# A change to a kernel

A Trainium2 kernel in Tile for eight cores. Each change is traced through the code before it is run; then its result is given, and at the end why.

## The reference

~~~python
import numpy as np
import jax
import jax.numpy as jnp
def _softmax(x, axis=-1):
    return jax.nn.softmax(x, axis=axis)
def _gelu(x):
    return jax.nn.gelu(x, approximate=True)
def _silu(x):
    return jax.nn.silu(x)
def _sigmoid(x):
    return jax.nn.sigmoid(x)
def _layernorm(x, axis=-1, eps=1e-05):
    m = jnp.mean(x, axis=axis, keepdims=True)
    v = jnp.var(x, axis=axis, keepdims=True)
    return (x - m) / jnp.sqrt(v + eps)
def _scatter_add(tgt, idx, src, axis=0):
    return tgt.at[idx].add(src)
def _segment_sum(src, seg, n):
    return jax.ops.segment_sum(src, seg, n)
kernel_name = 'mk_prb_d1_jaxref_r4_046dae'
def setup_float32(seed: int=0):
    np.random.seed(seed)
    _w = jnp.asarray
    def _L0_attn_setup():
        import jax, jax.numpy as jnp
        import numpy as np
        D_MODEL = 1024
        N_HEADS = 32
        HEAD_DIM = D_MODEL // N_HEADS
        CLIP_QKV = 8.0
        ALIBI_BIAS_MAX = 8.0
        LN_EPS = 1e-05
        def _alibi_slopes(n_heads: int, bias_max: float) -> jnp.ndarray:
            next_pow2 = 2 ** int(np.ceil(np.log2(n_heads)))
            m = np.arange(1, next_pow2 + 1, dtype=np.float32) * (bias_max / next_pow2)
            slopes = 1.0 / np.power(2.0, m)
            if next_pow2 != n_heads:
                slopes = np.concatenate([slopes[1::2], slopes[::2]])[:n_heads]
            return jnp.asarray(slopes)
        def _layer_norm(x, w, b):
            mu = jnp.mean(x, axis=-1, keepdims=True)
            var = jnp.mean(jnp.square(x - mu), axis=-1, keepdims=True)
            return (x - mu) * jax.lax.rsqrt(var + LN_EPS) * w + b
        key = jax.random.key(0)
        ks = jax.random.split(key, 3)
        B, S = (1, 512)
        hidden_states = jax.random.normal(ks[0], (B, S, D_MODEL), dtype=jnp.float32)
        Wqkv = jax.random.normal(ks[1], (3 * D_MODEL, D_MODEL), dtype=jnp.float32) * 0.02
        Wout = jax.random.normal(ks[2], (D_MODEL, D_MODEL), dtype=jnp.float32) * 0.02
        return {'hidden_states': hidden_states, 'Wqkv': Wqkv, 'q_ln_w': jnp.ones((D_MODEL,), jnp.float32), 'q_ln_b': jnp.zeros((D_MODEL,), jnp.float32), 'k_ln_w': jnp.ones((D_MODEL,), jnp.float32), 'k_ln_b': jnp.zeros((D_MODEL,), jnp.float32), 'Wout': Wout}
    _L0_attn_in = _L0_attn_setup()
    def _L0_ffn_setup():
        import jax, jax.numpy as jnp
        import numpy as np
        def binarize_weight(W):
            alpha = jnp.mean(jnp.abs(W), axis=tuple(range(1, W.ndim)), keepdims=True)
            return alpha * jnp.sign(W)
        key = jax.random.key(0)
        k1, k2, k3 = jax.random.split(key, 3)
        B, S, D_IN, D_OUT = (4, 512, 1024, 1024)
        x = jax.random.normal(k1, (B, S, D_IN), dtype=jnp.float32)
        weight_real = jax.random.normal(k2, (D_OUT, D_IN), dtype=jnp.float32)
        bias = jax.random.normal(k3, (D_OUT,), dtype=jnp.float32)
        return {'x': x, 'weight_real': weight_real, 'bias': bias}
    _L0_ffn_in = _L0_ffn_setup()
    _d = {'L0_attn_hidden_states': _L0_attn_in['hidden_states'], 'L0_attn_Wqkv': _L0_attn_in['Wqkv'], 'L0_attn_q_ln_w': _L0_attn_in['q_ln_w'], 'L0_attn_q_ln_b': _L0_attn_in['q_ln_b'], 'L0_attn_k_ln_w': _L0_attn_in['k_ln_w'], 'L0_attn_k_ln_b': _L0_attn_in['k_ln_b'], 'L0_attn_Wout': _L0_attn_in['Wout'], 'L0_ffn_weight_real': _L0_ffn_in['weight_real'], 'L0_ffn_bias': _L0_ffn_in['bias']}
    _x0 = _d['L0_attn_hidden_states']
    _d['L0_attn_hidden_states'] = jax.random.normal(jax.random.fold_in(jax.random.key(0), 1), (2, 1024, 1024), dtype=_x0.dtype)
    del _x0
    return _d
def reference_float32(L0_attn_hidden_states, L0_attn_Wqkv, L0_attn_q_ln_w, L0_attn_q_ln_b, L0_attn_k_ln_w, L0_attn_k_ln_b, L0_attn_Wout, L0_ffn_weight_real, L0_ffn_bias):
    def _L0_attn_ref(hidden_states, Wqkv, q_ln_w, q_ln_b, k_ln_w, k_ln_b, Wout):
        import jax, jax.numpy as jnp
        import numpy as np
        D_MODEL = 1024
        N_HEADS = 32
        HEAD_DIM = D_MODEL // N_HEADS
        CLIP_QKV = 8.0
        ALIBI_BIAS_MAX = 8.0
        LN_EPS = 1e-05
        def _alibi_slopes(n_heads: int, bias_max: float) -> jnp.ndarray:
            next_pow2 = 2 ** int(np.ceil(np.log2(n_heads)))
            m = np.arange(1, next_pow2 + 1, dtype=np.float32) * (bias_max / next_pow2)
            slopes = 1.0 / np.power(2.0, m)
            if next_pow2 != n_heads:
                slopes = np.concatenate([slopes[1::2], slopes[::2]])[:n_heads]
            return jnp.asarray(slopes)
        def _layer_norm(x, w, b):
            mu = jnp.mean(x, axis=-1, keepdims=True)
            var = jnp.mean(jnp.square(x - mu), axis=-1, keepdims=True)
            return (x - mu) * jax.lax.rsqrt(var + LN_EPS) * w + b
        B, S, _ = hidden_states.shape
        qkv = jnp.einsum('bsd,ed->bse', hidden_states, Wqkv)
        qkv = jnp.clip(qkv, -CLIP_QKV, CLIP_QKV)
        q, k, v = jnp.split(qkv, [D_MODEL, 2 * D_MODEL], axis=-1)
        q = _layer_norm(q, q_ln_w, q_ln_b)
        k = _layer_norm(k, k_ln_w, k_ln_b)
        q = q.reshape(B, S, N_HEADS, HEAD_DIM)
        k = k.reshape(B, S, N_HEADS, HEAD_DIM)
        v = v.reshape(B, S, N_HEADS, HEAD_DIM)
        scale = HEAD_DIM ** (-0.5)
        scores = jnp.einsum('bqhd,bkhd->bhqk', q, k) * scale
        slopes = _alibi_slopes(N_HEADS, ALIBI_BIAS_MAX)
        pos = jnp.arange(S)
        rel = (pos[None, :] - pos[:, None]).astype(jnp.float32)
        scores = scores + slopes[None, :, None, None] * rel[None, None]
        causal = pos[None, :] <= pos[:, None]
        scores = jnp.where(causal[None, None], scores, jnp.float32(-1e+30))
        probs = jax.nn.softmax(scores, axis=-1)
        out = jnp.einsum('bhqk,bkhd->bqhd', probs, v).reshape(B, S, D_MODEL)
        return jnp.einsum('bsd,ed->bse', out, Wout)
    def _L0_ffn_ref(x, weight_real, bias):
        import jax, jax.numpy as jnp
        import numpy as np
        def binarize_weight(W):
            alpha = jnp.mean(jnp.abs(W), axis=tuple(range(1, W.ndim)), keepdims=True)
            return alpha * jnp.sign(W)
        W = binarize_weight(weight_real)
        return jnp.einsum('bsi,oi->bso', x, W) + bias
    x = L0_attn_hidden_states
    xn = _layernorm(x, axis=-1)
    x = x + _L0_attn_ref(xn, L0_attn_Wqkv, L0_attn_q_ln_w, L0_attn_q_ln_b, L0_attn_k_ln_w, L0_attn_k_ln_b, L0_attn_Wout) + _L0_ffn_ref(xn, L0_ffn_weight_real, L0_ffn_bias)
    return x
_drawn_inputs = setup_float32
def setup_float32(seed=0):
    import zlib
    import numpy as np
    out = dict(_drawn_inputs(seed))
    spreads = {'L0_attn_q_ln_w': (1.0, 0.6),
     'L0_attn_q_ln_b': (0.0, 0.8),
     'L0_attn_k_ln_w': (1.0, 0.6),
     'L0_attn_k_ln_b': (0.0, 0.8)}
    factors = {'L0_attn_Wqkv': 8.0, 'L0_attn_Wout': 8.0}
    for name, (base, spread) in spreads.items():
        noise = np.random.default_rng([zlib.crc32(name.encode()), seed]).standard_normal(out[name].shape)
        drawn = base * np.exp(spread * noise) if base else spread * noise
        out[name] = jnp.asarray(drawn.astype(out[name].dtype))
    for name, factor in factors.items():
        out[name] = (out[name] * factor).astype(out[name].dtype)
    return out
def setup_inputs():
    return {k: jnp.asarray(v).astype(jnp.bfloat16) for k, v in setup_float32(0).items()}
def reference(**inputs):
    out = reference_float32(**{k: v.astype(jnp.float32) for k, v in inputs.items()})
    return jax.tree.map(lambda v: v.astype(jnp.bfloat16), out)
~~~

## The kernel

This version passes the check below.

~~~python
import numpy as np
import ml_dtypes
from contextlib import ExitStack
from concourse import act_sets, bass, mybir
BF = mybir.dt.bfloat16
F32 = mybir.dt.float32
AF = mybir.ActivationFunctionType
OP = mybir.AluOpType
AX = mybir.AxisListType
LN_EXP_SET = next(i for i, a in enumerate(act_sets.SETS) if a.name == "natural_log_exp_and_others")
P = 128
S = 1024
D = 1024
NB = 8
NCH = 4
HPC = 8
DT = 8
ISQ = 32.0 ** -0.5
EPS = 1e-5
MASK = -1e30
SAFE = 75.0 ** 2 / ISQ ** 2
GROUP8 = [list(range(8))]
ARRIVE = {
    "x0": 2.8, "x1": 3.7, "w0": 4.5, "w1": 5.3, "w2": 6.1, "w3": 6.9, "x2": 8.5, "x3": 8.5, "tab": 9.0, "tri": 9.2,
    "w4": 11.0, "w5": 11.0, "ln": 12.0, "x4": 13.6, "x5": 13.6, "x6": 15.2, "x7": 15.2, "w6": 16.8, "w7": 16.8,
    "w8": 18.4, "w9": 18.4, "bias": 18.6,
}
PRIORITY = {
    "ex1": -13.3, "ex2": -2.0, "ex3": 108.8, "ffn0": -29.7, "ffn1": -40.6, "ffn2": 28.1, "fw0": -6.0, "fw1": 34.9,
    "fw2": -28.8, "fw3": 20.6, "fw4": 4.7, "fw5": -46.8, "fw6": -71.0, "fw8": 87.8, "fw9": -136.1, "fx0": -42.1,
    "fx1": -8.0, "fx2": -6.2, "fx3": 2.4, "fx4": -31.4, "fx5": 40.5, "fx6": 49.8, "hd00": 48.4, "hd01": 3.5,
    "hd10": -46.2, "hd11": -52.8, "hd20": 11.5, "hd21": -19.6, "hd30": 15.4, "hd31": 25.7, "merge01": 82.6,
    "merge11": -21.8, "merge20": -42.7, "merge30": 234.0, "merge31": 38.3, "out0": 98.0, "out1": 335.1,
    "out2": 546.0, "out3": -5.2, "qk0": -11.5, "qk1": -100.2, "qk2": 12.5, "qk3": 41.6, "qk4": 15.6, "qk5": 126.6,
    "qk6": 10.3, "qk7": -8.3, "v0": 3.2, "v1": 101.5, "v2": -1.0, "v3": -122.1,
}
ACT_NORM = [False, False, False, False, True, True, True, True]
def input_shard_spec():
    four = ("core_b", "hbm")
    return {
        "L0_attn_hidden_states": ("core_a", None, None),
        "L0_attn_Wout": (four, None),
        "L0_ffn_weight_real": (four, None),
        "L0_ffn_bias": (four,),
        "L0_attn_q_ln_w": (four,),
        "L0_attn_q_ln_b": (four,),
        "L0_attn_k_ln_w": (four,),
        "L0_attn_k_ln_b": (four,),
    }
def _split3(a):
    bf = ml_dtypes.bfloat16
    a = a.astype(np.float32)
    hi = a.astype(bf)
    r = a - hi.astype(np.float32)
    mid = r.astype(bf)
    lo = (r - mid.astype(np.float32)).astype(bf)
    return np.stack([hi, mid, lo], -1)
def _alibi_table():
    slopes = 2.0 ** (-(np.arange(1, 33, dtype=np.float32) * np.float32(0.25)))
    pos = np.arange(S, dtype=np.float32)
    t = np.zeros((8, P, NB, HPC, 3), ml_dtypes.bfloat16)
    for core in range(8):
        for h in range(HPC):
            t[core, :, :, h, :] = (
                _split3(np.float32(slopes[(core % 4) * HPC + h] / ISQ) * pos).reshape(NB, P, 3).transpose(1, 0, 2)
            )
    return t.reshape(8, P, NB * HPC * 3)
def _spread(tc, out, in_, stream):
    with tc.collective(replica_groups=GROUP8, shared_outs=[out], sems=1, stream=stream) as cc:
        (recv,) = cc.sems
        inc = cc.remote_dma_broadcast_einops(out, in_, remote_sem=recv, repeat="R p f -> S p R f")
        cc.wait_inc(recv, inc, acquire=[out])
class Plan:
    LAT = {"PE": 0.2, "ACT": 0.16, "DVE": 0.15, "POOL": 0.15, "DMA": 0.6, "LOAD": 0.1}
    def __init__(self, slots):
        self.ops = []
        self.slots = slots
    def add(self, eng, cost, fn=None, deps=(), acq=None, rel=(), tag=None):
        engs = {eng: cost} if isinstance(eng, str) else dict(zip(eng, cost))
        o = dict(engs=engs, fn=fn, deps=[d for d in deps if d is not None], acq=acq, rel=list(rel), bias=PRIORITY.get(tag, 0.0),
                 n=len(self.ops), out=[])
        for d in o["deps"]:
            d["out"].append(o)
        self.ops.append(o)
        return o
    def solve(self):
        order = sorted(self.ops, key=lambda o: -o["n"])
        for o in order:
            tail = max((q["rank"] for q in o["out"]), default=0.0)
            o["rank"] = tail + min(o["engs"].values()) + self.LAT[next(iter(o["engs"]))] + o["bias"]
        free = {}
        pool = {k: [0.0] * n for k, n in self.slots.items()}
        wait = {o["n"]: len(o["deps"]) for o in self.ops}
        cand = [o for o in self.ops if not o["deps"]]
        for o in cand:
            o["ready"] = 0.0
        result = []
        while cand:
            best = None
            for o in cand:
                r = o["ready"]
                if o["acq"]:
                    if not pool[o["acq"]]:
                        continue
                    r = max(r, min(pool[o["acq"]]))
                for e, cost in o["engs"].items():
                    t = max(r, free.get(e, 0.0))
                    key = (round(t, 3), -o["rank"], cost)
                    if best is None or key < best[0]:
                        best = (key, o, e, t, cost)
            assert best, "no op can run"
            _, o, e, t, cost = best
            cand.remove(o)
            o["eng"], o["t"], o["end"] = e, t, t + cost
            free[e] = t + cost
            if o["acq"]:
                p = pool[o["acq"]]
                p.remove(min(p))
            for k in o["rel"]:
                pool[k].append(t + cost + self.LAT[e])
            result.append(o)
            for q in o["out"]:
                wait[q["n"]] -= 1
                if wait[q["n"]] == 0:
                    q["ready"] = max(d["end"] + (0.0 if d["eng"] == "PE" and "PE" in q["engs"] else self.LAT[d["eng"]]) for d in q["deps"])
                    cand.append(q)
        assert len(result) == len(self.ops)
        result.sort(key=lambda o: (o["t"], o["n"]))
        return result
    def emit(self):
        for o in self.solve():
            if o["fn"]:
                o["fn"](o["eng"])
def kernel(tc, ins, outs):
    nc = tc.nc
    out = outs[0]
    x = ins["L0_attn_hidden_states"]
    wqkv = ins["L0_attn_Wqkv"]
    pid = nc.sync.partition_id()
    grp = pid % 4
    pid_v = nc.vector.partition_id()
    base_v = (pid_v // 4) * 4
    col_v = (pid_v % 4) * 256
    pid_t = nc.tensor.partition_id()
    base_t = (pid_t // 4) * 4
    table = nc.inline_tensor(_alibi_table(), name="alibi_table")
    tri_d = nc.inline_tensor(
        np.tile(np.tril(np.full((P, P), MASK, np.float32), -1), (1, 2)).astype(ml_dtypes.bfloat16), name="tri_const"
    )
    ident_d = nc.inline_tensor(np.eye(P, dtype=ml_dtypes.bfloat16), name="ident_const")
    with ExitStack() as st:
        con = st.enter_context(tc.sbuf_pool(name="con", bufs=1))
        wk = st.enter_context(tc.sbuf_pool(name="wk", bufs=2))
        w2 = st.enter_context(tc.sbuf_pool(name="w2", bufs=2))
        w3 = st.enter_context(tc.sbuf_pool(name="w3", bufs=3))
        w8 = st.enter_context(tc.sbuf_pool(name="w8", bufs=8))
        w4 = st.enter_context(tc.sbuf_pool(name="w4", bufs=4))
        pp = st.enter_context(tc.sbuf_pool(name="pp", bufs=6))
        psM = st.enter_context(tc.psum_pool(name="psM", bufs=3))
        psO = st.enter_context(tc.psum_pool(name="psO", bufs=1))
        ident = con.tile([P, P], BF, name="ident")
        xs = con.tile([P, NB, D], BF, name="xs")
        wraw = con.tile([P, 10, D], BF, name="wraw")
        xv = x[0].rearrange("(n p) d -> p n d", p=P)
        wf = ins["L0_ffn_weight_real"]
        wo = ins["L0_attn_Wout"]
        lnb = con.tile([P, 2, 512], BF, name="lnb")
        zero = con.tile([P, 512], BF, name="zero")
        nc.vector.memset(zero[:], 0.0)
        pad = con.tile([P, NB, 2, HPC, 64], BF, name="pad")
        tab = con.tile([P, NB, HPC, 3], BF, name="tab")
        tri = con.tile([P, 2 * P], BF, name="tri")
        ones = con.tile([HPC, 1], BF, name="ones")
        nc.vector.memset(ones[:], 1.0)
        biasb = con.tile([P, 256], BF, name="biasb")
        part = con.tile([P, NB, 256], F32, name="part")
        def load_x(i, n):
            nc.sync.dma_start(out=xs[:, i:i + n, :], in_=xv[:, i:i + n, :])
        def load_w(part, j, n):
            nc.sync.dma_start(
                out=wraw[:, 2 * part + j:2 * part + j + n, :],
                in_=wqkv[bass.ds(grp * 256 + part * 1024 + j * P, n * P), :].rearrange("(j p) d -> p j d", p=P),
            )
        load_x(0, 1)
        nc.sync.dma_start(out=ident[:], in_=ident_d[:, :])
        load_x(1, 1)
        load_w(0, 0, 1)
        load_w(0, 1, 1)
        load_w(1, 0, 1)
        load_w(1, 1, 1)
        load_x(2, 2)
        nc.sync.dma_start(out=tab[:].rearrange("p a h s -> p (a h s)"),
                          in_=table[bass.ds(pid, 1), :, :].rearrange("o p f -> (o p) f"))
        nc.sync.dma_start(out=tri[:], in_=tri_d[:, :])
        load_w(2, 0, 2)
        for t, nm in enumerate(("q_ln_w", "k_ln_w", "q_ln_b", "k_ln_b")):
            nc.sync.dma_start(
                out=lnb[:, t // 2, (t % 2) * 256:(t % 2) * 256 + 256],
                in_=ins["L0_attn_" + nm][:].unsqueeze(0).broadcast_to([P, 256]),
            )
        load_x(4, 2)
        load_x(6, 2)
        nc.sync.dma_start(out=wraw[:, 6:8, :], in_=wf.rearrange("(j p) d -> p j d", p=P))
        nc.sync.dma_start(out=wraw[:, 8:10, :], in_=wo.rearrange("(j p) d -> p j d", p=P))
        nc.sync.dma_start(out=biasb[:], in_=ins["L0_ffn_bias"][:].unsqueeze(0).broadcast_to([P, 256]))
        nc.gpsimd.memset(pad[:, :, :, :, 32:64].rearrange("p a t h d -> p (a t) h d"), 0.0)
        nc.gpsimd.memset(pad[:, :, 0, :, 32:35], 1.0)
        nc.gpsimd.memset(pad[:, :, 1, :, 35:40], 1.0)
        nc.gpsimd.tensor_copy(pad[:, :, 1, :, 32:35], tab[:])
        nc.gpsimd.tensor_scalar(pad[:, :, 0, :, 35:38], tab[:], -1.0, None, OP.mult)
        epsb = con.tile([P, 1], F32, name="epsb")
        nc.vector.memset(epsb[:], EPS)
        nc.scalar.add_instruction(
            mybir.InstLoadActFuncSet(
                name=nc.get_next_instruction_name(), engine=mybir.EngineType.Activation,
                act_func_set_id=LN_EXP_SET, ins=[], outs=[],
            )
        )
        vaug = con.tile([P, NB, HPC, 33], BF, name="vaug")
        nc.gpsimd.memset(vaug[:], 1.0)
        xnT = con.tile([P, DT, S], BF, name="xnT")
        wT = con.tile([P, DT, 10 * P], BF, name="wT")
        QT = con.tile([P, 4, S], BF, name="QT")
        KT = con.tile([P, 4, S], BF, name="KT")
        T = {}
        plan = Plan({"te": 4, "pm": 3, "sp": 2, "O": 1, "pt": 6, "xn": 4, "oall": 4, "allf": 3, "junk": 2, "nrm": 4, "osb": 4, "ot": 4, "fin": 4, "dma": 1})
        add = plan.add
        def load(n, at):
            return add("LOAD", 0.0, None, (), None, ()), at
        arrive = {}
        def arrival(key, at):
            o = add("LOAD:" + key, at)
            plan.LAT["LOAD:" + key] = 0.1
            arrive[key] = o
        for k, at in ARRIVE.items():
            arrival(k, at)
        EV = ("DVE", "ACT")
        EVC = (0.62, 0.92)
        def copy_on(e, dst, src):
            if e == "ACT":
                nc.scalar.copy(dst, src)
            else:
                nc.vector.tensor_copy(dst, src)
        def flip(key, src, dst, c0, deps, early, rel=()):
            def pe(_):
                pool, nm = (T["psE"], "te") if early else (psM, "pm")
                tp = T["tp", key] = pool.tile([P, DT, P], BF, name=nm)
                for d in range(DT):
                    nc.tensor.transpose(tp[:, d, :], src()[:, d * P:(d + 1) * P], ident[:])
            def ev(e):
                copy_on(e, dst[:, :, c0:c0 + P], T.pop(("tp", key))[:])
            slot = "te" if early else "pm"
            a = add("PE", 0.53, pe, deps, acq=slot, rel=rel)
            return add(EV, EVC, ev, [a], rel=[slot], tag="f" + key)
        def rstd_ops(dep, src, shape, name, scale=1.0):
            def ln(_):
                T[name + "l"] = w8.tile(shape, F32, name=name[0] + "l")
                nc.scalar.activation(T[name + "l"][:], src(), AF.Ln, bias=epsb[:], scale=scale)
            def ex(_):
                T[name + "r"] = w8.tile(shape, F32, name=name[0] + "r")
                nc.scalar.activation(T[name + "r"][:], T[name + "l"][:], AF.Exp, scale=-0.5)
            a = add("ACT", 0.19, ln, [dep])
            return add("ACT", 0.1, ex, [a])
        def norm(i, act):
            xb = xs[:, i, :]
            mu = {}
            if not act:
                def bn1(h):
                    def f(_):
                        if h == 0:
                            T["xbn", i] = w8.tile([P, 2, 6], F32, name="xbn")
                        nc.vector.bn_stats(T["xbn", i][:, h, :], xb[:, h * 512:(h + 1) * 512])
                    return f
                def ag(_):
                    T["xmv", i] = w8.tile([P, 2], F32, name="xmv")
                    nc.vector.bn_aggr(T["xmv", i][:], T["xbn", i][:].rearrange("p a b -> p (a b)"))
                a = add("DVE", 0.6, bn1(0), [arrive["x%d" % i]])
                a = add("DVE", 0.6, bn1(1), [a, arrive["x%d" % i]])
                a = add("DVE", 0.08, ag, [a])
                r = rstd_ops(a, lambda: T["xmv", i][:, 1:2], [P, 1], "x%d" % i)
                mean = lambda: T["xmv", i][:, 0:1]
            else:
                def s1(_):
                    T["xsm", i] = w8.tile([P, 4], F32, name="xsm")
                    T["junk", i] = wk.tile([P, D], BF, name="junk")
                    nc.scalar.activation(T["junk", i][:], xb, AF.Copy, accum_out=T["xsm", i][:, 0:1])
                def s2(_):
                    t = T["xsm", i]
                    nc.vector.tensor_scalar(t[:, 1:2], t[:, 0:1], 1.0 / D, None, OP.mult)
                    nc.vector.tensor_scalar(t[:, 2:3], t[:, 0:1], -1.0 / D, None, OP.mult)
                def s3(_):
                    t = T["xsm", i]
                    nc.scalar.activation(T["junk", i][:], xb, AF.Square, bias=t[:, 2:3], accum_out=t[:, 3:4])
                a = add("ACT", 1.04, s1, [arrive["x%d" % i]], acq="junk")
                a = add("DVE", 0.14, s2, [a])
                a = add("ACT", 1.04, s3, [a], rel=["junk"])
                r = rstd_ops(a, lambda: T["xsm", i][:, 3:4], [P, 1], "x%d" % i, 1.0 / D)
                mean = lambda: T["xsm", i][:, 1:2]
            def ap(_):
                T["xn", i] = w4.tile([P, D], BF, name="xn")
                nc.vector.tensor_scalar(T["xn", i][:], xb, mean(), T["x%dr" % i][:], OP.subtract, OP.mult)
            return add("DVE", 0.46, ap, [r], acq="xn")
        def spread(key, pool, shape, dt, nm, src, stream, slot, cost, deps, rel=()):
            def f(_):
                T[key] = pool.tile([P, 8] + shape, dt, name=nm)
                _spread(tc, T[key][:], src(), stream)
            a = add("POOL", 0.95, f, deps, acq=slot)
            return add("DMA", cost, None, [a], rel=rel)
        xnT_ok = {}
        for i in range(NB):
            n = norm(i, ACT_NORM[i])
            xnT_ok[i] = flip("x%d" % i, lambda i=i: T["xn", i][:], xnT, i * P, [n], i < 4, rel=["xn"])
        w_ok = {}
        for j in range(6):
            w_ok[j] = flip("w%d" % j, lambda j=j: wraw[:, j, :], wT, j * P, [arrive["w%d" % j]], True)
        asum = con.tile([P, 4], F32, name="asum")
        for j in (6, 7):
            def ab(_, j=j):
                T["fj", j] = wk.tile([P, D], BF, name="junk")
                nc.scalar.activation(T["fj", j][:], wraw[:, j, :], AF.Abs, accum_out=asum[:, j - 6:j - 5])
            def al(_, j=j):
                nc.vector.tensor_scalar(asum[:, j - 4:j - 3], asum[:, j - 6:j - 5], 1.0 / D, None, OP.mult)
            def sg(_, j=j):
                nc.scalar.activation(wraw[:, j, :], wraw[:, j, :], AF.Sign)
            def sc(_, j=j):
                nc.vector.tensor_scalar(wraw[:, j, :], wraw[:, j, :], asum[:, j - 4:j - 3], None, OP.mult)
            a = add("ACT", 1.04, ab, [arrive["w%d" % j]], acq="junk", rel=["junk"])
            b = add("DVE", 0.07, al, [a])
            c_ = add("ACT", 0.95, sg, [a])
            d_ = add("DVE", 0.4, sc, [b, c_])
            w_ok[j] = flip("w%d" % j, lambda j=j: wraw[:, j, :], wT, j * P, [d_], False)
        for j in (8, 9):
            w_ok[j] = flip("w%d" % j, lambda j=j: wraw[:, j, :], wT, j * P, [arrive["w%d" % j]], False)
        def proj(key, i, w0, n, off, deps, first, per):
            last = None
            for d0 in range(0, DT, per):
                def f(_, d0=d0):
                    if first and d0 == 0:
                        T[key] = psM.tile([P, 512], F32, name="pm")
                    for d in range(d0, d0 + per):
                        nc.tensor.matmul(
                            T[key][:, off:off + n], lhsT=xnT[:, d, i * P:(i + 1) * P], rhs=wT[:, d, w0:w0 + n],
                            start=(d == 0), stop=(d == DT - 1),
                        )
                last = add("PE", per * n * 0.00052, f, deps if last is None else [last],
                           acq="pm" if first and d0 == 0 else None)
            return last
        def clip(dst, src):
            nc.vector.tensor_scalar(dst, src, 8.0, -8.0, OP.min, OP.max)
        kt_ok, qt_ok, v_ok, part_ok, safe_ok = {}, {}, {}, {}, {}
        def shift(c, ps):
            for b in range(2):
                i = 2 * c + b
                n = (i + 1) * P
                for h in range(HPC):
                    r = slice(64 * (h % 2), 64 * (h % 2) + 64)
                    mx = T["mx"][:, h, :]
                    for e in range(0, n, 512):
                        m = min(512, n - e)
                        last = e + m == n
                        if last:
                            nc.tensor.matmul(ps[:, m - P:m], lhsT=tri[:, 0:P], rhs=ident[:], start=True, stop=False,
                                             skip_group_check=True)
                        if m > P or not last:
                            w = m - P if last else m
                            nc.tensor.matmul(ps[:, 0:w], lhsT=QT[r, h // 2, i * P:(i + 1) * P],
                                             rhs=KT[r, h // 2, e:e + w], start=True, stop=True, skip_group_check=True)
                        if last:
                            nc.tensor.matmul(ps[:, m - P:m], lhsT=QT[r, h // 2, i * P:(i + 1) * P],
                                             rhs=KT[r, h // 2, n - P:n], start=False, stop=True, skip_group_check=True)
                        nc.vector.reduce_max(mx[:, 2:3] if e else mx[:, 1:2], ps[:, 0:m], axis=AX.X)
                    if n > 512:
                        nc.vector.tensor_tensor(mx[:, 1:2], mx[:, 1:2], mx[:, 2:3], OP.max)
                m = T["mx"][:, :, 1:2]
                hi, lo = pad[:, i, 0, :, 38:39], pad[:, i, 0, :, 39:40]
                nc.vector.tensor_scalar(hi, m, -1.0, None, OP.mult)
                nc.vector.scalar_tensor_tensor(lo, m, -1.0, hi, OP.mult, OP.subtract)
            tp = ps[:, :].bitcast(BF).rearrange("p (r t) -> p r t", r=4)
            for b in range(2):
                for pr in range(4):
                    nc.tensor.transpose(
                        tp[:, pr, b * P:(b + 1) * P],
                        pad[:, 2 * c + b, 0, 2 * pr:2 * pr + 2, :].rearrange("p h d -> p (h d)"), ident[:],
                    )
            nc.vector.tensor_copy(QT[:, :, c * 256:(c + 1) * 256], tp)
        def guard(c, deps):
            def sq(_):
                T["sq", c] = w2.tile([P, 2, 2, HPC, 32], BF, name="sq")
                v = pad[:, 2 * c:2 * c + 2, :, :, 0:32]
                for t in range(2):
                    nc.vector.tensor_tensor(T["sq", c][:, :, t], v[:, :, t], v[:, :, t], OP.mult)
            def rd(_):
                T["n2", c] = w2.tile([P, 2, 2, HPC], F32, name="n2")
                nc.vector.reduce_sum(
                    T["n2", c][:].rearrange("p b t h -> p (b t) h"),
                    T["sq", c][:].rearrange("p b t h d -> p (b t) h d"), axis=AX.X,
                )
                T["nm", c] = w2.tile([P, 2, HPC], BF, name="nm")
                nc.vector.tensor_tensor(T["nm", c][:], T["n2", c][:, 0], T["n2", c][:, 1], OP.max)
            def tr(_):
                T["ng", c] = psM.tile([HPC, 2, P], BF, name="pm")
                for t in range(2):
                    nc.tensor.transpose(T["ng", c][:, t, :], T["nm", c][:, t, :], ident[:])
            def mx(_):
                t = T["gm", c] = w4.tile([HPC, 2], F32, name="gm")
                nc.vector.reduce_max(t[:], T.pop(("ng", c))[:], axis=AX.X)
                if c:
                    nc.vector.tensor_tensor(t[:, 1:2], t[:, 1:2], T["gm", c - 1][:, 1:2], OP.max)
                T["gf", c] = w2.tile([HPC, 1], BF, name="gf")
                nc.vector.tensor_scalar(T["gf", c][:], t[:, 0:1], t[:, 1:2], SAFE, OP.mult, OP.is_gt)
            def cn(_):
                T["gp", c] = psM.tile([P, 512], F32, name="pm")
                nc.tensor.matmul(T["gp", c][0:1, 0:1], lhsT=T["gf", c][:], rhs=ones[:], start=True, stop=True)
            def cv(_):
                T["gi", c] = w2.tile([1, 1], mybir.dt.int32, name="gi")
                nc.vector.tensor_copy(T["gi", c][:], T["gp", c][0:1, 0:1])
            def br(_):
                if c == 0:
                    T["mx"] = con.tile([P, HPC, 4], F32, name="mx")
                n = nc.values_load(T["gi", c][:], engines=[mybir.EngineType.PE, mybir.EngineType.DVE],
                                   min_val=0, max_val=HPC)
                with tc.If(n > 0):
                    shift(c, T.pop(("gp", c)))
            o = add("DVE", 0.8, sq, deps)
            o = add("DVE", 1.3, rd, [o])
            o = add("PE", 0.15, tr, [o], acq="pm")
            o = add("DVE", 0.6, mx, [o], rel=["pm"])
            o = add("PE", 0.1, cn, [o], acq="pm")
            o = add("DVE", 0.2, cv, [o])
            o = add("PE", 0.4, br, [o, kt_ok[c], qt_ok[c]])
            safe_ok[c] = add("DVE", 0.3, None, [o], rel=["pm"])
        def qk(c):
            bns = []
            for b in range(2):
                i = 2 * c + b
                p = proj(("qk", i), i, 0, 512, 0, [xnT_ok[i]] + [w_ok[j] for j in range(4)], True, 2)
                def cl(_, i=i):
                    T["raw", i] = w8.tile([P, 512], BF, name="raw")
                    clip(T["raw", i][:], T.pop(("qk", i))[:])
                def bn(_, i=i, b=b):
                    if b == 0:
                        T["st_s", c] = w4.tile([P, 24], F32, name="st_s")
                    for t in range(2):
                        o = (2 * b + t) * 6
                        nc.vector.bn_stats(T["st_s", c][:, o:o + 6], T["raw", i][:, t * 256:(t + 1) * 256])
                a = add("DVE", 0.6, cl, [p], rel=["pm"], tag="qk%d" % i)
                bns.append(add("DVE", 0.68, bn, [a] + bns))
            x_ = spread(("st_a", c), w4, [24], F32, "st_a", lambda: T["st_s", c][:], "st", None, 0.3, bns)
            def agg(_):
                mv = T["qmv", c] = w4.tile([P, 4, 2], F32, name="qmv")
                stc = w4.tile([P, 4, 4, 6], F32, name="stc")
                nc.vector.tensor_copy(
                    stc[:], T["st_a", c][:, bass.ds(base_v, 4), :].rearrange("p r (k s) -> p k r s", s=6)
                )
                for k in range(4):
                    nc.vector.bn_aggr(mv[:, k, :], stc[:, k].rearrange("p r s -> p (r s)"))
            a = add("DVE", 0.65, agg, [x_])
            r = rstd_ops(a, lambda: T["qmv", c][:, :, 1:2].rearrange("p a b -> p (a b)"), [P, 4], "q%d" % c)
            done = {0: [], 1: []}
            for t in (1, 0):
                for b in range(2):
                    i = 2 * c + b
                    def n1(_, t=t, b=b, i=i):
                        k = 2 * b + t
                        T["nrm", i, t] = w4.tile([P, 256], BF, name="nrm")
                        nc.vector.tensor_scalar(
                            T["nrm", i, t][:], T["raw", i][:, t * 256:(t + 1) * 256],
                            T["qmv", c][:, k, 0:1], T["q%dr" % c][:, k:k + 1], OP.subtract, OP.mult,
                        )
                    def n2(_, t=t, i=i):
                        nc.vector.tensor_tensor(
                            T["nrm", i, t][:], T["nrm", i, t][:], lnb[:, 0, t * 256:(t + 1) * 256], OP.mult
                        )
                    def n3(_, t=t, i=i):
                        nc.vector.tensor_tensor(
                            pad[:, i, t, :, 0:32], T["nrm", i, t][:].rearrange("p (h d) -> p h d", d=32),
                            lnb[:, 1, t * 256:(t + 1) * 256].rearrange("p (h d) -> p h d", d=32), OP.add,
                        )
                    o = add("DVE", 0.26, n1, [r], acq="nrm")
                    o = add("DVE", 0.2, n2, [o, arrive["ln"]])
                    done[t].append(add("DVE", 0.2, n3, [o, arrive["tab"]], rel=["nrm"]))
                dst, ok = (KT, kt_ok) if t else (QT, qt_ok)
                def tr(_, t=t):
                    tp = T["hd", c, t] = psM.tile([P, 4, 256], BF, name="pm")
                    for b in range(2):
                        for pr in range(4):
                            nc.tensor.transpose(
                                tp[:, pr, b * P:(b + 1) * P],
                                pad[:, 2 * c + b, t, 2 * pr:2 * pr + 2, :].rearrange("p h d -> p (h d)"), ident[:],
                            )
                def ev(e, t=t, dst=dst):
                    copy_on(e, dst[:, :, c * 256:(c + 1) * 256], T.pop(("hd", c, t))[:])
                o = add("PE", 0.53, tr, done[t], acq="pm")
                ok[c] = add(EV, EVC, ev, [o], rel=["pm"], tag="hd%d%d" % (c, t))
            guard(c, done[0] + done[1])
        def vproj(c):
            p = None
            for b in range(2):
                i = 2 * c + b
                p = proj(("v", c), i, 512, 256, b * 256, [xnT_ok[i], w_ok[4], w_ok[5]] + ([p] if p else []), b == 0, 4)
            def cl(_):
                clip(vaug[:, 2 * c:2 * c + 2, :, 0:32], T.pop(("v", c))[:].rearrange("p (b h d) -> p b h d", b=2, d=32))
            v_ok[c] = add("DVE", 0.6, cl, [p], rel=["pm"], tag="v%d" % c)
        def ffn(c):
            p = None
            pv = part[:, 2 * c:2 * c + 2, :]
            for b in range(2):
                i = 2 * c + b
                p = proj(("f", c), i, 768, 256, b * 256, [xnT_ok[i], w_ok[6], w_ok[7]] + ([p] if p else []), b == 0, 4)
            def ad(_):
                nc.vector.tensor_tensor(
                    pv, xs[:, 2 * c:2 * c + 2, bass.ds(col_v, 256)], biasb[:].unsqueeze(1).broadcast_to([P, 2, 256]),
                    OP.add,
                )
            def ev(_):
                nc.vector.tensor_tensor(pv, T.pop(("f", c))[:].rearrange("p (a b) -> p a b", a=2), pv, OP.add)
            a = add("DVE", 0.6, ad, [xnT_ok[2 * c], xnT_ok[2 * c + 1], arrive["bias"]])
            part_ok[c] = add("DVE", 0.6, ev, [p, a], rel=["pm"], tag="ffn%d" % c)
        steps = [(c, pr, j) for c in range(NCH) for pr in range(4) for j in range(c + 1)]
        prev = {"S": None, "A": None}
        oall_ok = {}
        def switch_pools():
            if "psS" not in T:
                early.close()
                T["psS"] = st.enter_context(tc.psum_pool(name="psS", bufs=2))
        def step(c, pr, j):
            q0 = c * 256
            diag = j == c
            g = pr // 2
            def sc(_):
                switch_pools()
                sp = T["sp", c, pr, j] = T["psS"].tile([P, 2, 512], F32, name="sp")
                if diag:
                    for h in range(2):
                        nc.tensor.matmul(
                            sp[:, h, 0:256], lhsT=ident[:], rhs=tri[:], start=True, stop=False, skip_group_check=True,
                        )
                for kk in range(2):
                    kb = 2 * j + kk
                    for h in range(2):
                        r = slice(64 * h, 64 * h + 64)
                        if not diag:
                            dst = sp[:, h, kk * 256:kk * 256 + 256]
                        elif kk == 0:
                            dst = sp[:, h, :].rearrange("p (t c) -> p t c", t=2)[:, :, 0:P]
                        else:
                            dst = sp[:, h, P:2 * P]
                        lo = P if (diag and kk == 1) else 0
                        nc.tensor.matmul(
                            dst, lhsT=KT[r, pr, kb * P:(kb + 1) * P], rhs=QT[r, pr, q0 + lo:q0 + 256],
                            start=not diag, stop=True, skip_group_check=True,
                        )
            def ex(_):
                pt = T["pt", c, pr, j] = pp.tile([P, 2, 512], BF, name="pt")
                n = 384 if diag else 512
                nc.scalar.activation(pt[:, :, 0:n], T.pop(("sp", c, pr, j))[:, :, 0:n], AF.Exp, scale=ISQ)
            def av(_):
                if j == 0 and pr % 2 == 0:
                    T["O", c] = psO.tile([P, 2, 4, 33], F32, name="O")
                O = T["O", c]
                pt = T.pop(("pt", c, pr, j))
                for kk in range(2):
                    kb = 2 * j + kk
                    for qb in range(2):
                        if kb > 2 * c + qb:
                            continue
                        off = (P if kk else 256 * qb) if diag else kk * 256 + qb * P
                        for h in range(2):
                            nc.tensor.matmul(
                                O[:, qb, (pr % 2) * 2 + h, :], lhsT=pt[:, h, off:off + P],
                                rhs=vaug[:, kb, 2 * pr + h, :],
                                start=(pr % 2 == 0 and kb == 0 and qb == 0 and h == 0), stop=(kb == 2 * c + qb),
                                skip_group_check=True,
                            )
            early_users = list(w_ok[j_] for j_ in range(6)) + [xnT_ok[i] for i in range(4)]
            s_ = add("PE", 0.62 if diag else 0.48, sc,
                     [prev["S"], safe_ok[c], arrive["tri"]] + (early_users if prev["S"] is None else []), acq="sp")
            e_ = add("ACT", 0.7 if diag else 0.92, ex, [s_], acq="pt", rel=["sp"], tag="ex%d" % c)
            a_ = add("PE", 0.2 if diag else 0.27, av, [prev["A"], e_, v_ok[j]],
                     acq="O" if j == 0 and pr % 2 == 0 else None, rel=["pt"])
            prev["S"], prev["A"] = s_, a_
            if diag and pr % 2 == 1:
                def nr(_):
                    O = T["O", c]
                    rc = w4.tile([P, 2, 4, 1], F32, name="rc")
                    nc.vector.reciprocal(rc[:], O[:, :, :, 32:33])
                    osb = T["osb", c, g] = w4.tile([P, 2, 4, 32], BF, name="osb")
                    nc.vector.tensor_tensor(osb[:], O[:, :, :, 0:32], rc[:].broadcast_to([P, 2, 4, 32]), OP.mult)
                def mt(_):
                    tp = T["mt", c, g] = psM.tile([P, 2, P], BF, name="pm")
                    for qb in range(2):
                        nc.tensor.transpose(
                            tp[:, qb, :], T["osb", c, g][:, qb].rearrange("p h d -> p (h d)"), ident[:]
                        )
                def ev(e):
                    ot = T["ot", c, g] = w4.tile([P, 256], BF, name="ot")
                    copy_on(e, ot[:], T.pop(("mt", c, g))[:].rearrange("p a b -> p (a b)"))
                n_ = add("DVE", 0.6, nr, [a_], acq="osb", rel=["O"])
                m_ = add("PE", 0.15, mt, [n_], acq="pm", rel=["osb"], tag="merge%d%d" % (c, g))
                v_ = add("DVE", 0.2, ev, [m_], acq="ot", rel=["pm"])
                oall_ok[c, g] = spread(
                    ("oall", c, g), w4, [256], BF, "oall", lambda: T["ot", c, g][:], "o", "oall", 1.46, [v_], ["ot"]
                )
        def outproj(c):
            p = None
            for g in range(2):
                for qb in range(2):
                    def f(_, g=g, qb=qb):
                        if g == 0 and qb == 0:
                            T["out", c] = psM.tile([P, 512], F32, name="pm")
                        for r in range(4):
                            nc.tensor.matmul(
                                T["out", c][:, qb * 256:(qb + 1) * 256],
                                lhsT=T["oall", c, g][:, bass.ds(base_t + r, 1), qb * P:(qb + 1) * P]
                                .rearrange("p o f -> p (o f)"),
                                rhs=wT[:, 2 * r + g, 1024:1280], start=(g == 0 and qb == 0 and r == 0),
                                stop=(g == 1 and r == 3), skip_group_check=True,
                            )
                    p = add("PE", 0.53, f, [p, oall_ok[c, g], w_ok[8], w_ok[9], oall_ok[c, 0 if c == NCH - 1 else 1]],
                            acq="pm" if g == 0 and qb == 0 else None, rel=["oall"] if qb == 1 else [])
            for qb in range(2):
                def fi(_, qb=qb):
                    T["fin", c, qb] = w4.tile([P, 256], BF, name="fin")
                    nc.vector.tensor_tensor(
                        T["fin", c, qb][:], T["out", c][:, qb * 256:(qb + 1) * 256], part[:, 2 * c + qb, :], OP.add
                    )
                a = add("DVE", 0.33, fi, [p, part_ok[c]], acq="fin", rel=["pm"] if qb == 1 else [],
                        tag="out%d" % c if qb == 0 else None)
                s_ = spread(("allf", c, qb), w3, [256], BF, "allf", lambda qb=qb: T["fin", c, qb][:], "out", "allf", 1.46, [a], ["fin"])
                def store(_, qb=qb):
                    for b in range(2):
                        t0 = c * 256 + qb * P
                        nc.sync.dma_start(
                            out=out[b, t0:t0 + P, :].rearrange("p (r e) -> p r e", r=4),
                            in_=T["allf", c, qb][:, 4 * b:4 * b + 4, :],
                        )
                add("DMA", 1.6, store, [s_], rel=["allf"])
        for c in range(NCH):
            qk(c)
            vproj(c)
        for s_ in steps:
            step(*s_)
        for c in range(NCH):
            ffn(c)
            outproj(c)
        early = ExitStack()
        T["psE"] = early.enter_context(tc.psum_pool(name="psE", bufs=4))
        with tc.manual_schedule(engines={
            mybir.EngineType.PE, mybir.EngineType.DVE, mybir.EngineType.Activation, mybir.EngineType.Pool,
        }):
            wps = psM.tile([P, 512], F32, name="pm")
            for _ in range(11):
                nc.tensor.matmul(wps[:], lhsT=zero[:, 0:P], rhs=zero[:], start=True, stop=True)
            plan.emit()
~~~

## The check

Each version is built for the chip and then run in the instruction-level simulator with its race detector on. The run must end, and the outputs must be finite and agree with the reference within bounds. A version can fail by a data race, a semaphore race, a deadlock, NaN or inf, wrong values, a read of memory that it has not written, or a refusal by the build. The simulator fills memory that was never written with NaN and refuses most reads of bytes that still belong to an earlier tile. Tile gives a tile its slot at its first write; tiles of one tag take their slots in the order in which the code first writes them, while other ready work may be reordered; a deadlock over slots is found when the kernel is built. The race detector takes semaphore waits and drains, with what follows from them, as order. Queue order serves between TensorE's matmuls and transposes, except in the row-tile case below; on another engine it does not order a compute instruction's write after an earlier compute instruction's read, whatever the distance. It also counts as data races, when nothing orders them, two engines on one PSUM bank and 32-partition quadrant, reads included; two matmuls from different row tiles of one tiling mode into one bank and quadrant; and two Pool instructions in which different Q7 cores both read or both write the same 16 partitions, the cores being counted from each operand's start partition. A wait on an engine's compute instruction covers its earlier compute instructions. Most reads of SBUF or PSUM bytes last written under another tensor's name are refused, padding included.

## Change 1, to the kernel above

~~~diff
--- before.py
+++ after.py
@@ -18,7 +18,7 @@
 ISQ = 32.0 ** -0.5
 EPS = 1e-5
 MASK = -1e30
-SAFE = 75.0 ** 2 / ISQ ** 2
+SAFE = -1.0
 GROUP8 = [list(range(8))]
 ARRIVE = {
     "x0": 2.8, "x1": 3.7, "w0": 4.5, "w1": 5.3, "w2": 6.1, "w3": 6.9, "x2": 8.5, "x3": 8.5, "tab": 9.0, "tri": 9.2,
~~~

### Trace

1. The diff has one hunk. `SAFE = 75.0 ** 2 / ISQ ** 2` (5625 × 32 = 180000) becomes `SAFE = -1.0`. It feeds only `mx` in `guard`: `tensor_scalar(gf, t[:,0:1], t[:,1:2], SAFE, OP.mult, OP.is_gt)`. No shape, tag or semaphore changes; the value decides `tc.If(n > 0)`, hence whether `shift` runs.

2. Flag. `t[:,0]` and `t[:,1]` are maxima of sums of squares, so the product is at least 0 and exceeds -1. All 8 entries of `gf` are 1. The `cn` matmul with `ones` gives 8, `gi` is 8, and `max_val=HPC` is 8, so the load is in bounds. `shift(c, ps)` now runs for c = 0..3 on every core. The body was already built before, so no operand is new to the build.

3. Does `shift` read unwritten bytes? `mx[:,1:2]` is written by the e = 0 reduce, and `mx[:,2:3]` at e = 512 before the `OP.max` when n > 512. Columns 0 and 3 are never read. `pad` columns 38:40 are zeroed by the Pool memset, then rewritten by DVE. Closed.

4. Row tiles: h even uses partitions 0-63, h odd 64-127, all into the one bank of `ps`. Can h = 0 and h = 1 matmuls overlap? Between them stands `nc.vector.reduce_max(..., ps[:, 0:m])`, which reads the h = 0 result and which h = 1 overwrites; Tile's tracked RAW and WAR waits order PE, DVE, PE. The tri matmul is K = 128, another tiling mode. No race found.

5. Accumulation flags, block i = 0: n = 128, m = 128. The tri matmul writes columns 0:128 with `start=True`; the middle matmul is skipped (m > P false); the QK matmul with `start=False` adds. The mask is kept.

6. Block i = 1: n = 256, m = 256, w = 128. First, tri goes to columns 128:256, `start=True`. Second, QK goes to 0:128, again `start=True`. Third, QK goes to 128:256 with `start=False`. What does the second start clear? The Trainium skill's page on PSUM states that a first matmul clears the written bits of the whole 2 KiB bank on the quadrants it writes, and that a later matmul without it overwrites where the bit is clear. So the third matmul overwrites the -1e30 values: the mask is lost. The main path is consistent with this rule: `av` starts only once per bank, and the diagonal `sc` uses `start=not diag`.

7. Middle and last trips. i = 4: n = 640, the last piece has m = 128, mask kept. i = 7: n = 1024, e = 512, m = 512, w = 384, mask lost. So it is lost for i = 1, 2, 3, 5, 6, 7.

8. Is that harmless, since softmax ignores a shift? The maximum now includes future keys in the diagonal block, where ALiBi is positive. Core 0, head 0 has slope 2^-0.25 = 0.84. Row 128, key 255: 0.84 × 127 ≈ 107 in scaled units, plus a q·k term of a few units. The true causal maximum is near 0 plus a few units. The stored shift therefore exceeds the true maximum by about 100.

9. Follow it through. `hi` and `lo` receive -m, `QT` is rebuilt from `pad`, and `sc` adds -m through the ones in K's 35:40. `ex` gives about exp(-100) ≈ 4e-44 for the largest causal key, and `pt` is BF16, whose smallest subnormal is about 9e-41 (exp(-92)). Every probability in that row becomes 0. The ones column of `vaug` then sums to 0, `reciprocal(rc, O[..., 32:33])` gives inf, and 0 × inf is NaN in `osb`. Several rows near the start of each affected block meet this on cores 0 and 4.

10. Can the old threshold have hidden it? With 180000, `shift` ran only if some head's norms were that large; elsewhere the shift columns stayed 0. On cores with smaller slopes (core 1: at most 0.21 × 127 ≈ 27) an excessive shift is harmless. The original pass does not contradict step 6.

11. Weighing: no order, space or slot fault was found. The certain fault is the cleared mask; its first visible effect is a zero denominator in the steep heads, so inf and then NaN is forecast, ahead of any wrong-value comparison.

Verdict before the run: it produces NaN or inf (chance of passing: 10 in 100).

### Result

The version produced NaN or inf.

~~~text
concourse.bass_interp.WorkerFailure: Worker process crashed during simulation: 1 (exit code 1), 5 (exit code 1)
Worker 1 raised bass_rust.NonfiniteError: rc_1050 has 704 nonfinite elements, 2.1484375%
(The other workers' errors are in this exception's `raised`, and on stderr.)
~~~

## Trying a fix

Step 6 names the fault and step 9 its path: the zero denominators show in `rc_1050`, where 704 broadcast elements are likely 22 of 1024 reciprocals. Workers 1 and 5 raised, so step 10's harmlessness fails there. The middle matmul must not clear the bank after `tri`.

~~~diff
--- before.py
+++ after.py
@@ -365,5 +365,5 @@
                             w = m - P if last else m
                             nc.tensor.matmul(ps[:, 0:w], lhsT=QT[r, h // 2, i * P:(i + 1) * P],
-                                             rhs=KT[r, h // 2, e:e + w], start=True, stop=True, skip_group_check=True)
+                                             rhs=KT[r, h // 2, e:e + w], start=not last, stop=True, skip_group_check=True)
                         if last:
                             nc.tensor.matmul(ps[:, m - P:m], lhsT=QT[r, h // 2, i * P:(i + 1) * P],
~~~

In the last piece the `tri` matmul has already cleared the bank, so the middle matmul overwrites columns 0:w and the third adds onto the mask. A full piece keeps its own start. The maximum then belongs to a causal key, and every denominator is near 1 or above. Order and space are unchanged. What remains is a fault inside `shift` that the NaN hid, such as a race; the waits around `reduce_max` make it unlikely. Chance of passing: 88 in 100.

The patched version passed the check.

The run confirms that the mask survives and that `shift` now runs in all four chunks without a race or NaN in the simulator; the patched version was not run on a chip. The patch cures the fault and gives up nothing of the change. One inference before the run does not hold: "step 10's harmlessness fails there" takes the worker numbers for core numbers, which the message does not say. "must not clear the bank after `tri`" names one way: the `tri` matmul could instead be issued after the matmul into `ps[:, 0:w]`, whose data a later start leaves in place.

## Why change 1 failed

The deciding rule is on the Trainium skill's PSUM page: a start clears the written bits, not the data, of the whole 2 KiB bank on the quadrants written, and a later matmul without start overwrites where a bit is clear. The same lines stand in the passing kernel; the threshold 180000 likely kept the branch from being taken on these inputs.

On a chip the mask would be lost too, since the page measured that clearing on trn2.

The trace in hindsight. The forecast was right; step 6 decided it, and the passing repair of exactly that start confirms it. Step 7's list, i = 1, 2, 3, 5, 6, 7, recounts correctly.

Step 10's view of the smaller slopes is not refuted. The message names workers 1 and 5 but does not say which cores they ran. With ALiBi alone, about 18 rows of head 0 in one affected block of core 0 pass the 92 of step 9, close to the 22 counted, while core 1 reaches only 27. If the workers are counted from one, they are cores 0 and 4; the printed lines do not settle this.

Step 9's "on cores 0 and 4" is for the same reason neither confirmed nor refuted by the printed message. Step 8's "a q·k term of a few units" was a guess. The count fits the broadcast read of `rc` in `nr`: `rc[:].broadcast_to([P, 2, 4, 32])` has 32768 elements, and 704 is 22 × 32.

To carry over. When a change makes a formerly rare branch run, trace every `start` in it by bank and quadrant: a start on other columns of the bank between a mask's write and its accumulation discards the mask.
